# A change to a kernel

A Trainium2 kernel in raw Bass. Each change is traced through the code before it is run; then its result is given, and at the end why.

## The inputs

The reference program's inputs, by name, type and shape:

~~~text
x: float32 [6250, 256]
src: int32 [100000]
dst: int32 [100000]
edge_weight: float32 [100000]
L0_gnn_eps: float32 [1]
L0_gnn_W1: float32 [256, 256]
L0_gnn_b1: float32 [256]
L0_gnn_g1: float32 [256]
L0_gnn_be1: float32 [256]
L0_gnn_W2: float32 [256, 256]
L0_gnn_b2: float32 [256]
L0_gnn_g2: float32 [256]
L0_gnn_be2: float32 [256]
L0_ffn_Wr: float32 [256, 8]
L0_ffn_br: float32 [8]
L0_ffn_ln_g: float32 [8, 256]
L0_ffn_ln_b: float32 [8, 256]
L0_ffn_W1: float32 [8, 256, 1024]
L0_ffn_b1: float32 [8, 1024]
L0_ffn_W2: float32 [8, 1024, 256]
L0_ffn_b2: float32 [8, 256]
L1_gnn_c1_w1: float32 [256, 256]
L1_gnn_c1_b1: float32 [256]
L1_gnn_c1_w2: float32 [256, 256]
L1_gnn_c1_b2: float32 [256]
L1_gnn_c1_g: float32 [256]
L1_gnn_c1_b: float32 [256]
L1_gnn_bn1_g: float32 [256]
L1_gnn_bn1_b: float32 [256]
L1_gnn_c2_w1: float32 [256, 256]
L1_gnn_c2_b1: float32 [256]
L1_gnn_c2_w2: float32 [256, 256]
L1_gnn_c2_b2: float32 [256]
L1_gnn_c2_g: float32 [256]
L1_gnn_c2_b: float32 [256]
L1_gnn_bn2_g: float32 [256]
L1_gnn_bn2_b: float32 [256]
L1_ffn_sW1: float32 [256, 256]
L1_ffn_sb1: float32 [256]
L1_ffn_sW2: float32 [256, 128]
L1_ffn_sb2: float32 [128]
L1_ffn_sW3: float32 [128, 256]
L1_ffn_sb3: float32 [256]
L1_ffn_eW1: float32 [4, 256, 128]
L1_ffn_eb1: float32 [4, 128]
L1_ffn_eW2: float32 [4, 128, 64]
L1_ffn_eb2: float32 [4, 64]
L1_ffn_eW3: float32 [4, 64, 256]
L1_ffn_eb3: float32 [4, 256]
L1_ffn_gW: float32 [256, 4]
L1_ffn_gb: float32 [4]
~~~

## The kernel

This version passes the check below. Parts that the changes do not touch are left out, as marked.

~~~python
from contextlib import ExitStack
import numpy as np
import concourse.bass as bass
from concourse import mybir
F32 = mybir.dt.float32
I32 = mybir.dt.int32
I16 = mybir.dt.int16
BF16 = mybir.dt.bfloat16
ALU = mybir.AluOpType
ACT = mybir.ActivationFunctionType
AX = mybir.AxisListType
P = 128
# ... lines 13 to 15 left out
NB = 50
# ... lines 17 to 22 left out
SRC, DST, WEIGHT = range(3)
# ... lines 24 to 58 left out
KC = NA * G
STREAMS = ((0, 2), (1, 4), (4, 6))
CUTS = (0, NEAR, NEAR + HALF, NA)
NEAR_LOOPS, FAR_LOOPS = NEAR // 2, HALF
TOP = max(t0 + w for t0, w in STREAMS)
# ... lines 64 to 66 left out
ZW = 800
# ... lines 68 to 103 left out
def pair_rows(c, s):
    t0, w = STREAMS[s]
    return c.pair_dram[s][0:NB * P * w, :].rearrange("(p n) d -> p (n d)", p=P)
# ... lines 107 to 118 left out
def add_pairs(pool, c, f, n, r, k, before):
# ... lines 120 to 128 left out
    pool.indirect_dma_start(c.pair_dram[1 + s], bass.IndirectOffsetOnAxis(ap=goal[:, j:j + 1], axis=0),
# ... lines 130 to 139 left out
def prepare(nc, c, a):
    def run(block, sb, sem):
# ... lines 142 to 166 left out
        def _(sp):
# ... lines 168 to 180 left out
            sp.dma_start(c.eps[:], a["L0_gnn_eps"][None, :].to_broadcast([P, 1])).then_inc(c.eps_in, 16)
# ... lines 182 to 193 left out
        def _(act):
            act.wait_ge(zero_made, 1)
            act.copy(c.zeros, zero[:, 0:1].to_broadcast([P, ZERO])).then_inc(blank, 1)
            act.wait_ge(blank, 1)
            act.wait_ge(c.x_in[1], 16 * (X_PART // 4))
            for k in range(1, COPIES):
                act.dma_start(c.sum_dram[k].rearrange("(p n r) d -> p n (r d)", p=P, r=ZERO // D),
                              c.zeros[:, None, :].to_broadcast([P, SUM_ROWS * D // P // ZERO, ZERO])).then_inc(c.blanked[k], 16)
            act.dma_start(c.sum_dram[0][NB * P:SUM_ROWS, :], c.zeros[:, 0:D]).then_inc(c.blanked[0], 16)
        @block.gpsimd
        def _(pool):
# ... lines 205 to 222 left out
            pool.memset(high[:], float(P * STREAMS[0][1] - 1)).then_inc(bounds_set, 1)
            pool.wait_ge(bounds_set, 2)
            ends = [(t0 * P, (t0 + w) * P - 1) for t0, w in STREAMS[1:]] + [(-1, N)]
# ... lines 226 to 251 left out
        def _(dve):
# ... lines 253 to 267 left out
            keys = turned[DST].rearrange("r (h e) -> r h e", h=2)
            dve.tensor_reduce(range_f[:, :, 0], keys, AX.X, ALU.min).then_inc(v, 1)
            dve.tensor_reduce(range_f[:, :, 1], keys, AX.X, ALU.max).then_inc(v, 1)
# ... lines 271 to 282 left out
            for h in range(2):
                tt(range_rows[:, 0:NG * 2].rearrange("k (h r w) -> k h r w", h=2, w=2)[:, h],
                   range_f[:, h, None, :].to_broadcast([GR, GR, 2]), c.ident[0:GR, 0:GR, None].to_broadcast([GR, GR, 2]), ALU.mult).then_inc(v, 1)
# ... lines 286 to 323 left out
def load_lane(eng, c, g, h):
    eng.dma_start(lanes_of(c, h), c.src_dram[bass.ds(g * GE, GE)][None, :].to_broadcast([P, GE])).then_inc(c.lane_in[h], 16)
def scattered_sum(nc, c, a):
# ... lines 327 to 329 left out
    def run(block, sb, sem):
# ... lines 331 to 366 left out
        keys, local, weight, other_key = [af[:, at + i * KC:at + (i + 1) * KC] for i in range(4)]
# ... lines 368 to 378 left out
        blank_rows = af[:, at:at + ZW]
        assert at + ZW <= PROW
# ... lines 381 to 385 left out
        keys_set, keys_turned, keys_copied, half_made, key_out, rows_blank = (
            sem(n) for n in ("keys_set", "keys_turned", "keys_copied", "half_made", "key_out", "rows_blank"))
# ... lines 388 to 391 left out
        DW = STREAMS[0][1]
# ... lines 393 to 397 left out
        DENSE_STEPS = 5
        DENSE_FROM = NJ - NJ // DENSE_STEPS
        assert DW * P == D and NJ % DENSE_STEPS == 0 and DENSE_FROM > NEAR_LOOPS + 1
        near_ready, near_free, far_out = ([sem(f"{n}{r}") for r in range(2)] for n in ("near_ready", "near_free", "far_out"))
        near_added, near_clear, near_blanked = sem("near_added"), sem("near_clear"), sem("near_blanked")
# ... lines 403 to 411 left out
                return LOOPS * UN + h
            at = nc.s_assert_within(first + i, 0, LOOPS - (h > 0), skip_runtime_bounds_check_because=ROUNDS_OR_NONE)
            return at * UN + h
        def tiles_of(eng, g, n):
            _, ends = nc.values_load_multi_w_load_instructions(
                c.dst_ranges[0:1, bass.ds(g * 2, n * 2)], engines=[eng], min_val=0, max_val=FULL + 1,
                skip_runtime_bounds_check_because=CLAMPED)
            return [(nc.s_assert_within(ends[2 * u], 0, FULL, skip_runtime_bounds_check_because=CLAMPED), ends[2 * u + 1])
                    for u in range(n)]
        def within(b):
            return nc.s_assert_within(b, 0, FULL, skip_runtime_bounds_check_because=CLAMPED)
        def in_order(eng, first, ahead_of, now, after=lambda n: None, beside=lambda i, h, side: None, ranges=None):
            def tiles(i, n=UN):
                return tiles_of(ranges, group_at(first, i, 1) - 1, n)
            def step(i, h, ends):
                nxt = ends[h + 1] if h + 1 < len(ends) else None
                ahead_of(i + (h + 1) // UN, (h + 1) % UN, nxt)
                now(i, h, ends[h])
            left = loops_left(eng)
            ends = tiles(0, UN + 1)
            ahead_of(0, 0, ends[0])
            for h in range(UN):
                step(0, h, ends)
                after(h + 1)
                beside(0, h, "keys")
            for lo, hi, side in ((1, NEAR_LOOPS + 1, "both"), (NEAR_LOOPS + 1, DENSE_FROM, "far"), (DENSE_FROM, NJ, "dense")):
                with eng.Fori(lo, hi) as i:
                    ends = tiles(i, UN + 1)
                    for h in range(UN):
                        step(i, h, ends)
                        beside(i, h, side)
            with eng.Fori(NJ, left) as i:
                ends = tiles(i, UN + 1)
                for h in range(UN):
                    step(i, h, ends)
            ends = tiles_of(ranges, LOOPS * UN, TAIL)
            for h in range(TAIL):
                if h + 1 < TAIL:
                    ahead_of(left, h + 1, ends[h + 1], LOOPS * UN + h + 1)
                now(left, h, ends[h], LOOPS * UN + h)
        def side_groups(i, side):
            near = [(0, r, (i - 1) * 2 + r, r * 3) for r in range(2)]
            far = [(1, r, (i - 1) * 2 + (NEAR + r), 1 + r * 3) for r in range(2)]
            return {"both": near + far, "far": far, "dense": far, "keys": []}[side]
        assert FAR_LOOPS == NJ - 1 and NEAR == 2 * NEAR_LOOPS and HALF == FAR_LOOPS and 2 * FAR_LOOPS == NA - NEAR
        @block.sync
        def _(sp):
            first = first_loop(sp)
            def lane(i, h):
                take(sp, lane_free[h % LR])
                load_lane(sp, c, group_at(first, i, h), h)
            for h in range(LR):
                load_lane(sp, c, first * UN + h, h)
            load_w(sp, c, 0, a["L0_gnn_W1"])
            load_w(sp, c, 1, a["L0_gnn_W2"])
            sp.dma_start(c.router_w[:], a["L0_ffn_Wr"].rearrange("(k p) n -> p k n", p=P)).then_inc(c.router_in, 16)
            sp.dma_start(c.router_b[:], a["L0_ffn_br"][None, :].to_broadcast([P, E8])).then_inc(c.router_in, 16)
            def key_lane(r, g):
                take(sp, key_lane_free[r])
                sp.dma_start(key_lanes[r], c.key_dram[bass.ds(g * GE, GE)][None, :].to_broadcast([P, GE])).then_inc(key_lane_in[r], 16)
            def blank_pairs(i, s, per, n):
                sp.dma_start(pair_rows(c, s)[:, bass.ds((i * per + n) * ZW, ZW)], blank_rows).then_inc(pairs_blanked, 16)
            def both(i, blank=None, start=0):
                for h in range(start, UN):
                    lane(i, h)
                    if h == 1:
                        key_lane(0, (i - 1) * 2)
                    if h == 2:
                        key_lane(1, (i - 1) * 2 + NEAR)
                    if h == 4:
                        key_lane(0, (i - 1) * 2 + 1)
                    if h == 5:
                        key_lane(1, (i - 1) * 2 + (NEAR + 1))
                    if blank is not None and h < 5:
                        s = 1 + h % 2 if h < 4 else 2
                        blank_pairs(blank, s, 1 + s, h // 2)
            def load_matrix(i, h):
                b, r = (i - DENSE_FROM) * DENSE_STEPS + h, h % 2
                take(sp, matrix_free[r])
                sp.dma_start(matrix[r], pair_rows(c, 0)[:, bass.ds(b * 2 * D, 2 * D)]).then_inc(matrix_in[r], 16)
# ... lines 492 to 499 stand in the diff
                        key_lane(1, (i - 1) * 2 + (NEAR + 1))
            for h in range(LR, UN):
                lane(0, h)
            for h in range(LR):
                lane(1, h)
            sp.wait_ge(half_made, 1)
# ... lines 506 to 515 stand in the diff
                if s:
                    sp.dma_start(c.pair_dram[s][NB * P * w:, :], blank_rows[:, 0:P]).then_inc(pairs_blanked, 16)
            both(1, start=LR)
            BLANKS = NB * P // (2 * ZW) * 4
            assert BLANKS == 16 and 2 + BLANKS == NEAR_LOOPS and [w for t0, w in STREAMS[1:]] == [4, 6]
            with sp.Fori(2, NEAR_LOOPS) as i:
                both(i, blank=i - 2)
            both(NEAR_LOOPS)
            with sp.Fori(NEAR_LOOPS + 1, DENSE_FROM) as i:
                far(i)
            sp.wait_ge(near_added, 16 * NEAR * G)
            sp.wait_ge(begun[2], 16)
            with sp.Fori(DENSE_FROM, NJ) as i:
                far(i, dense=True)
            left = loops_left(sp)
            with sp.Fori(NJ, left) as i:
                for h in range(UN):
                    lane(i, h)
            for h in range(TAIL):
                lane(None, h)
            sp.wait_ge(cols, 1)
            for lo, w, at in ((0, KD, 0), (KD * E8, KD, KD), (2 * KD * E8, KH, 2 * KD)):
                sp.dma_start(c.expert_dram[:, :, at:at + w].rearrange("e p w -> p e w"),
                             c.pcol[:, P + lo:P + lo + E8 * w].rearrange("p (e w) -> p e w", w=w)).then_inc(record_out, 16)
            sp.wait_ge(record_out, 48)
            sp.wait_ge(pairs_blanked, 16 * (2 + 5 * BLANKS))
        @block.gpsimd
        def _(pool):
            def first_adds(h):
                take(pool, msg_ready[h % LR])
                for j in range(G):
                    at, n = h * G + j, h * G + j - COPIES
                    before = [w for w in range(at) if homes[w] == homes[at]]
                    if before:
                        pool.wait_ge(added[before[-1]], 16)
                    else:
                        pool.wait_ge(c.blanked[homes[at]], 16)
                    if n >= 0 and n not in before:
                        pool.wait_ge(added[n], 16)
                    if homes[at] == 0 and not before:
                        for w in begun:
                            pool.wait_ge(w, 16)
                    pool.sem_inc(msg_free[n // G % LR], 1)
                    pool.indirect_dma_start(c.sum_dram[homes[at]],
                                            bass.IndirectOffsetOnAxis(ap=idx[:, h % LR, j:j + 1], axis=0),
                                            msg[:, h % LR * G + j, :], None, compute_op=ALU.add).then_inc(added[at], 16)
            def near_add(i, n):
                r, j = n // G % 2, n % G
                done = (i - 1) * (2 * G) + n
                if j == 0:
                    take(pool, near_ready[r])
                if not isinstance(done, int) or done:
                    pool.wait_ge(near_added, done * 16)
                    pool.sem_inc(near_clear, 1)
                    if j == 0:
                        pool.sem_inc(near_free[1 - r], 1)
                if isinstance(done, int) and done == 0:
                    pool.wait_ge(near_blanked, 32)
                goals = near_rec[r][:, j // 2, 2 * P:REC].bitcast(I32)
                pool.indirect_dma_start(c.pair_dram[0], bass.IndirectOffsetOnAxis(ap=goals[:, j % 2:j % 2 + 1], axis=0),
                                        near_rec[r][:, j // 2, j % 2 * P:(j % 2 + 1) * P], None, compute_op=ALU.add).then_inc(near_added, 16)
            def add_rows(i, h, near=()):
                take(pool, msg_ready[h % LR])
                for j in range(G):
                    at, n = h * G + j, h * G + j - COPIES
                    if n >= 0:
                        pool.wait_ge(added[n], i * 16 + 16)
                    else:
                        pool.wait_ge(added[n + NS], i * 16)
                    pool.sem_inc(msg_free[n // G % LR], 1)
                    pool.indirect_dma_start(c.sum_dram[at % COPIES],
                                            bass.IndirectOffsetOnAxis(ap=idx[:, h % LR, j:j + 1], axis=0),
                                            msg[:, h % LR * G + j, :], None, compute_op=ALU.add).then_inc(added[at], 16)
                    if at % 3 == 2 and at // 3 in near:
                        near_add(i, at // 3 - 2)
            pool.wait_ge(grown_ready, 1)
            tiles, rows = first_rows[1]
            for t in tiles:
                ins = pool.tensor_scalar(rows[:, (t - tiles[0]) * D:(t - tiles[0] + 1) * D], c.X[:, t, :], grown[:, t:t + 1], None, ALU.mult)
            chain(pool, ins, spread)
# ... lines 596 to 606 left out
            with pool.Fori(NEAR_LOOPS + 2, left) as i:
                for h in range(UN):
                    add_rows(i, h)
            for h in range(TAIL):
                add_rows(left, h)
            pool.wait_ge(near_added, 16 * NEAR * G)
            for n in range(NS):
                pool.wait_ge(added[n], left * 16 + 16 * (n < TAIL * G))
        @block.scalar
        def _(act):
            def scale_mix(b, s):
                take(act, mixed[s])
                take(act, coef_free[s])
                chain(act, act.activation(coef[s], mix[s][:], ACT.Copy, scale=c.rstd[:, bass.ds(b, 1)]), small)
                act.sem_inc(coef_ready[s], 1)
                act.sem_inc(pick_free[s], 1)
                act.sem_inc(mix_free[s], 1)
            def ahead_of(i, h, ends, g=None):
                scale_mix(ends[0], h % 2)
            def now(i, h, ends, g=None):
                s, r = h % 2, h % LR
                lo, hi = ends
                with act.If(lo + 1 < hi):
                    with act.Fori(lo + 1, hi) as b:
                        scale_mix(within(b), 2)
                take(act, msg_free[r], G)
                take(act, goal_ready[r])
                act.copy(idx[:, r, :], goal[:, r, :])
                take(act, fetched[s])
                for q in range(2):
                    ins = act.activation(msg[:, r * G + q * 2:r * G + q * 2 + 2, :].rearrange("p j d -> p (j d)"), out[s][q][:], ACT.Copy)
                chain(act, ins, small)
                act.sem_inc(out_free[s], 1)
                act.sem_inc(same_free[r], 1)
                act.sem_inc(msg_ready[r], 1)
            def x_beside(i, h):
                if h == 0:
                    act.copy(x_rows[:], c.X[:, bass.ds(i * 2, 2), :]).then_inc(x_rows_ready, 1)
                if h == 2:
                    take(act, x_turned)
                    act.copy(x_cols[:], seven[:].rearrange("p (a n) -> p a n", n=P)).then_inc(x_cols_ready, 1)
                if h == 5:
                    take(act, x_summed)
                    act.copy(c.x_router[:, bass.ds(i * 2, 2), :], seven[:, 0:2 * E8].rearrange("p (t e) -> p t e", e=E8)).then_inc(x_read, 1)
            def side_beside(i, h, side):
                for kind, r, g, at in side_groups(i, side):
                    if at != h - 1:
                        continue
                    rec, b = (near_rec, far_rec)[kind][r], kind * 2 + r
                    take(act, side_mixed)
                    if kind:
                        take(act, far_out[r], 16)
                    else:
                        take(act, near_free[r])
                    act.copy(rec[:, :, 2 * P:REC].bitcast(I32), goal_key[:, b, :].rearrange("p (h j) -> p h j", h=2))
                    chain(act, act.copy(rec[:, :, 0:2 * P], mix[2][:].rearrange("p (h w) -> p h w", h=2)), small)
                    act.sem_inc(mix_free[2], 1)
                    act.sem_inc(key_free[kind], 1)
                    act.sem_inc(goal_free[b], 1)
                    if kind:
                        act.dma_start(c.rec_dram[bass.ds(g - NEAR, 1)].rearrange("a h p w -> p (a h) w"), rec).then_inc(far_out[r], 16)
                    else:
                        act.sem_inc(near_ready[r], 1)
            def dense_beside(i, h):
                if h > 0:
                    b, r = (i - DENSE_FROM) * DENSE_STEPS + (h - 1), (h - 1) % 2
                    take(act, multiplied)
                    take(act, product_out[r], 16)
                    chain(act, act.copy(product[r], mix[2][:]), small)
                    act.sem_inc(mix_free[2], 1)
                    act.dma_start(c.near_dram[0:NB * P, :].rearrange("(p t) d -> p (t d)", t=NB)[:, bass.ds(b * 2 * D, 2 * D)], product[r]
                                  ).then_inc(product_out[r], 16)
                if h < DENSE_STEPS:
                    take(act, flipped)
                    for d in range(DW):
                        ins = act.activation(upright[h % 2][:, d * BLK:(d + 1) * BLK], mix[2][:, d * BLK:(d + 1) * BLK], ACT.Copy,
                                             scale=c.rstd[:, d:d + 1])
                    chain(act, ins, small)
                    act.sem_inc(mix_free[2], 1)
                    act.sem_inc(matrix_free[h % 2], 1)
# ... lines 687 to 700 stand in the diff
                    ins = act.activation(rows[:, (t - tiles[0]) * D:(t - tiles[0] + 1) * D], c.X[:, t, :], ACT.Copy, scale=grown[:, t:t + 1])
                chain(act, ins, small)
                act.dma_start(sums_at(tiles), rows[:, 0:len(tiles) * D]).then_inc(begun[n], 16)
            act.wait_ge(mean_ready[0], 1)
            centre(act, early)
            act.wait_ge(mean_ready[1], 1)
            centre(act, late_act)
            root(act, go, done, c.rstd)
            for s in range(3):
                act.sem_inc(coef_free[s], 1)
            for r in range(LR - 1):
                act.sem_inc(msg_free[r], G)
            if COPIES < G:
                act.sem_inc(msg_free[LR - 1], G - COPIES)
            take(act, scaled)
            act.wait_ge(centred, NB)
            act.wait_ge(grown_ready, 1)
            first_sum(2)
            for r in range(2):
                act.sem_inc(far_out[r], 16)
                act.sem_inc(near_free[r], 1)
                act.sem_inc(product_out[r], 16)
                act.sem_inc(matrix_free[r], 1)
            def first_ready():
                tiles, rows = first_rows[0]
                take(act, rows_scaled)
                act.dma_start(sums_at(tiles), rows[:, 0:len(tiles) * D]).then_inc(begun[0], 16)
            def fourth_sum():
                for k in range(COPIES):
                    act.wait_ge(c.blanked[k], 16)
                first_sum(3)
            in_order(act, first_loop(act), ahead_of, now, lambda n: (first_ready(), fourth_sum()) if n == 1 else None, beside=beside, ranges=mybir.EngineType.Activation)
            act.wait_ge(x_read, 1)
            for r in range(2):
                take(act, far_out[r], 16)
                take(act, product_out[r], 16)
        @block.tensor
        def _(pe):
            def mix_picks(h, s):
                take(pe, pick_ready[s])
                take(pe, mix_free[s])
                for j in range(G):
                    mm = pe.matmul(mix[s][:, j * P:(j + 1) * P], picks[s][:, j, :], same[h % LR][:, j, :], start=True, stop=True)
                mm.then_inc(mixed[s], 1)
            def rows_of(b, s, p, first):
                take(pe, coef_ready[p])
                for j in range(G):
                    mm = pe.matmul(out[s][j // 2][:, j % 2 * D:(j % 2 + 1) * D], coef[p][:, j * P:(j + 1) * P], tile_at(c.X, b),
                                   start=(first and j % 2 == 0), stop=True, skip_group_check=True)
                mm.then_inc(coef_free[p], 1)
            def ahead_of(i, h, ends, g=None):
                mix_picks(h, h % 2)
            def now(i, h, ends, g=None):
                s = h % 2
                lo, hi = ends
                take(pe, out_free[s])
                rows_of(lo, s, s, True)
                with pe.If(lo + 1 < hi):
                    with pe.Fori(lo + 1, hi) as b:
                        mix_picks(h, 2)
                        rows_of(within(b), s, 2, False)
                pe.matmul(out[s][1][0:32, 2 * D - 1:2 * D], c.blank[:], c.blank[:, 0:1], start=False, stop=True,
                          skip_group_check=True).then_inc(fetched[s], 1)
            pe.wait_ge(c.par_in, 16 * len(c.pat))
            for w in range(2):
                pe.transpose(c.ps[7][:, w * P:w * P + P], c.prow[:, w, :], c.ident[:]).then_inc(par_turned, 1)
            def x_beside(i, h):
                if h == 1:
                    take(pe, x_rows_ready)
                    take(pe, x_read)
                    for q in range(2):
                        for k in range(KD):
                            mm = pe.transpose(seven[:, (q * KD + k) * P:(q * KD + k + 1) * P], x_rows[:, q, k * P:(k + 1) * P], c.ident[:])
                    mm.then_inc(x_turned, 1)
                if h == 4:
                    take(pe, x_cols_ready)
                    pe.wait_ge(c.router_in, 32)
                    for q in range(2):
                        for k in range(KD):
                            mm = pe.matmul(seven[:, q * E8:(q + 1) * E8], x_cols[:, q * KD + k, :], c.router_w[:, k, :],
                                           start=(k == 0), stop=(k == KD - 1))
                    mm.then_inc(x_summed, 1)
            def side_beside(i, h, side):
                for kind, r, g, at in side_groups(i, side):
                    if at != h - 1:
                        continue
                    take(pe, side_ready[kind])
                    take(pe, mix_free[2])
                    for j in range(G):
                        mm = pe.matmul(mix[2][:, j * P:(j + 1) * P], same_key[kind][:, j, :], key_picks[kind][:, j, :], start=True, stop=True)
                    mm.then_inc(side_mixed, 1)
            def dense_beside(h):
                if h > 0:
                    r = (h - 1) % 2
                    take(pe, upright_ready[r])
                    take(pe, mix_free[2])
                    for q in range(2):
                        for d in range(DW):
                            mm = pe.matmul(mix[2][:, q * D:(q + 1) * D], upright[r][:, d * BLK + q * P:d * BLK + (q + 1) * P], c.X[:, d, :],
                                           start=(q == 0 and d == 0), stop=True, skip_group_check=True)
                    mm.then_inc(multiplied, 1)
                if h < DENSE_STEPS:
                    r = h % 2
                    take(pe, matrix_in[r], 16)
                    take(pe, mix_free[2])
                    for q in range(2):
                        for d in range(DW):
                            mm = pe.transpose(mix[2][:, d * BLK + q * P:d * BLK + (q + 1) * P], matrix[r][:, (q * DW + d) * P:(q * DW + d + 1) * P], c.ident[:])
# ... lines 809 to 817 stand in the diff
                    for b in range(3):
                        mm = pe.transpose(mix[2][0:KT, b * P:(b + 1) * P], keys[:, b * KT:(b + 1) * KT], c.ident[:])
                    mm.then_inc(keys_turned, 1)
            pe.wait_ge(cols, 1)
            pe.wait_ge(centred, NB)
            in_order(pe, first_loop(pe), ahead_of, now, beside=beside, ranges=mybir.EngineType.PE)
        @block.vector
        def _(dve):
            tt, ts = dve.tensor_tensor, dve.tensor_scalar
            first = first_loop(dve)
            def lane_firsts(i, h, g):
                r = h % LR
                lane = lanes_of(c, h)
                dve.wait_ge(c.lane_in[h], i * 16 + 16)
                take(dve, same_free[r])
                for j in range(G):
                    ins = dve.scalar_tensor_tensor(same[r][:, j, :], lane[:, j * P:(j + 1) * P], c.edges[:, SRC, bass.ds(g * G + j, 1)],
                                                   c.not_after[:], ALU.is_equal, ALU.mult, accum_out=seen[:, j:j + 1])
                chain(dve, ins, v)
                dve.sem_inc(lane_free[r], 1)
                chain(dve, dve.scalar_tensor_tensor(moved[:], seen[:], 1.5, c.other[:, bass.ds(g * G, G)], ALU.is_gt, ALU.mult), v)
                tt(goal[:, r, :], moved[:], c.row_of[:, bass.ds(g * G, G)], ALU.add).then_inc(goal_ready[r], 1)
            def pick(g, s, key):
                for j in range(G):
                    ins = ts(picks[s][:, j, :], c.iota[:], key(j), c.edges[:, WEIGHT, bass.ds(g * G + j, 1)], ALU.is_equal, ALU.mult)
                ins.then_inc(pick_ready[s], 1)
            def ahead_of(i, h, ends, g=None):
                g = group_at(first, i, h) if g is None else g
                lane_firsts(i, h, g)
                take(dve, pick_free[h % 2])
                pick(g, h % 2, lambda j: c.edges[:, DST, bass.ds(g * G + j, 1)])
            def now(i, h, ends, g=None):
                g = group_at(first, i, h) if g is None else g
                lo, hi = ends
                with dve.If(lo + 1 < hi):
                    with dve.Fori(lo + 1, hi) as b:
                        skip = nc.s_assert_within(b - lo, 1, FULL, skip_runtime_bounds_check_because=CLAMPED)
                        take(dve, pick_free[2])
                        chain(dve, ts(rest[:], c.edges[:, DST, bass.ds(g * G, G)], c.first[:, bass.ds(skip, 1)], None, ALU.subtract), v)
                        pick(g, 2, lambda j: rest[:, j:j + 1])
            def columns(t, s):
                return t[:, CUTS[s] * G:CUTS[s + 1] * G]
            def keys_first():
                firsts = c.dst_ranges[:, 0:2 * NA].rearrange("p (g w) -> p g w", w=2)[:, :, 0]
                by_group = lambda t: t.rearrange("p (g t) -> p g t", t=G)
                chain(dve, dve.tensor_copy(first_tile[:], firsts), v)
                chain(dve, dve.scalar_tensor_tensor(by_group(absolute), bcast(first_tile[:], G), float(P), by_group(c.edges[:, DST, 0:KC]),
                                                    ALU.mult, ALU.add), v)
                chain(dve, dve.tensor_copy(tile_i[:], absolute), v)
                chain(dve, ts(tile_i[:], tile_i[:], P.bit_length() - 1, None, ALU.logical_shift_right), v)
                chain(dve, dve.tensor_copy(tile_f[:], tile_i[:]), v)
            def keys_second():
                for s, (t0, w) in enumerate(STREAMS):
                    ts(columns(tile_f, s), columns(tile_f, s), float(t0), float(t0 + w - 1), ALU.max, ALU.min).then_inc(v, 1)
                    ts(spare_key[:, s:s + 1], c.node[:, 0:1], float(NB * P * w - MID), None, ALU.add).then_inc(v, 1)
                take(dve, v, 6)
                chain(dve, dve.scalar_tensor_tensor(local, tile_f[:], -float(P), absolute, ALU.mult, ALU.add), v)
                for s, (t0, w) in enumerate(STREAMS):
                    ts(columns(tile_f, s), columns(tile_f, s), -float(t0 + MID), None, ALU.add).then_inc(v, 1)
                take(dve, v, 3)
                for s, (t0, w) in enumerate(STREAMS):
                    dve.scalar_tensor_tensor(columns(keys, s), columns(c.row_of, s), float(w), columns(tile_f, s), ALU.mult, ALU.add).then_inc(v, 1)
                take(dve, v, 3)
                for s in range(3):
                    ts(columns(other_key, s), columns(keys, s), -1.0, spare_key[:, s:s + 1], ALU.mult, ALU.add).then_inc(v, 1)
                ts(weight, c.edges[:, WEIGHT, 0:KC], c.inside[:, 0:1], None, ALU.mult).then_inc(v, 1)
                take(dve, v, 4)
                dve.sem_inc(keys_set, 1)
            def keys_third():
                take(dve, keys_copied)
                dve.tensor_copy(key_half[0:KT], key_turned[0:KT, :].rearrange("c (b p) -> c b p", b=3)).then_inc(half_made, 1)
                for b in begun:
                    dve.wait_ge(b, 16)
                dve.memset(blank_rows, 0.0).then_inc(rows_blank, 1)
            def side_prepare(kind, r, g):
                b = kind * 2 + r
                take(dve, key_lane_in[kind], 16)
                take(dve, key_free[kind])
                for j in range(G):
                    ins = dve.scalar_tensor_tensor(same_key[kind][:, j, :], key_lanes[kind][:, j * P:(j + 1) * P], keys[:, bass.ds(g * G + j, 1)],
# ... lines 898 to 902 left out
                dve.scalar_tensor_tensor(goal_key[:, b, :], moved_key[:], float(MID), keys[:, bass.ds(g * G, G)], ALU.add, ALU.add)
# ... lines 904 to 907 left out
            def beside(i, h, side):
                for kind, r, g, at in side_groups(i, side):
                    if at == h:
                        side_prepare(kind, r, g)
                if side == "keys" and h == 1:
                    keys_first()
                if side == "keys" and h == 2:
                    keys_second()
                if side == "keys" and h == 5:
# ... lines 917 to 995 left out
def segment_sum(nc, c, edges, take_from, add_to, ranges, next_slot, next_w):
    def run(block, sb, sem):
# ... lines 998 to 1004 left out
        WA = [w * P for t0, w in STREAMS]
# ... lines 1006 to 1025 left out
        def _(sp):
            def step(t, d):
# ... lines 1028 to 1030 left out
                for s in range(len(STREAMS)):
                    sp.dma_start(step_rows[d][:, at:at + WA[s]], pair_rows(c, s)[:, bass.ds(t * WA[s], WA[s])]).then_inc(step_in[d], 16)
# ... lines 1033 to 1077 left out
        def _(pe):
# ... lines 1079 to 1104 left out
            assert STREAMS == ((0, 2), (1, 4), (4, 6)) and 1 <= LEFT <= RING and PER % DS == 0
# ... lines 1106 to 1120 left out
        def _(dve):
            def matrices(h, skip, s):
                cols = c.iota[:][:, None, :].to_broadcast([P, G, P])
                keys = edge[:, h, add_to, :][:, :, None].to_broadcast([P, G, P])
                if skip is None:
                    ins = dve.tensor_tensor(hot[:, s], cols, keys, ALU.is_equal)
                else:
                    ins = dve.scalar_tensor_tensor(hot[:, s], cols, c.first[:, bass.ds(skip, 1)], keys, ALU.add, ALU.is_equal)
# ... lines 1129 to 1541 left out
def message_rows(nc, c, w, w_ready, b_dram, from_x):
    def run(block, sb, sem):
# ... lines 1544 to 1553 left out
        def _(sp):
            sp.dma_start(bias[:], b_dram[None, :].to_broadcast([P, D])).then_inc(w_in, 16)
# ... lines 1556 to 1624 left out
def bcast(ap, n):
    return ap[:, :, None].to_broadcast([ap.shape[0], ap.shape[1], n])
def token_rows(c):
    return c.x_dram[SPARE:SPARE + TOKEN_ROWS, :].rearrange("(p t) d -> p (t d)", t=NB)
def router(nc, c):
    HB, HR = 5, 3
    XC = 10
    def run(block, sb, sem):
# ... lines 1633 to 1714 left out
        def _(dve):
# ... lines 1716 to 1724 left out
            chain(dve, tt(logit, bcast(old_mean[:], ne), c.ps[0][:, None, 0:ne].to_broadcast([P, NB, ne]), ALU.mult), v)
            chain(dve, tt(logit, logit, c.x_router[:], ALU.add), v)
            chain(dve, tt(logit, logit, bcast(c.rstd[:], ne), ALU.mult), v)
            chain(dve, tt(logit, logit, c.router_b[:, None, :].to_broadcast([P, NB, ne]), ALU.add), v)
# ... lines 1729 to 1783 left out
            chain(dve, tt(pos, pos, base[:, None, :].to_broadcast([P, NB, E8]), ALU.add), v)
# ... lines 1785 to 1801 left out
            for q in range(n2 // HB):
# ... lines 1803 to 1805 left out
                tt(hot_slot[r], c.iota[:][:, None, :].to_broadcast([P, HB, P]), bcast(both(lane)[:, at], P), ALU.is_equal)
# ... lines 1807 to 1824 left out
def expert_ffn(nc, c, a):
# ... lines 1826 to 1829 left out
    def run(block, sb, sem):
# ... lines 1831 to 1843 left out
        turn, ph, py = c.ps[0], c.ps[1:1 + HB], c.ps[1 + HB:3 + HB]
# ... lines 1845 to 1855 left out
        def _(sp):
            def load(i, s, wait):
# ... lines 1858 to 1868 left out
                sp.dma_start(b2[s], one(a["L0_ffn_b2"]).to_broadcast([P, D])).then_inc(slot_in[s], 16)
# ... lines 1870 to 2030 left out
def combine_message(nc, c, w, w_ready, b_dram):
    PARTS = ((0, 6), (6, 16), (16, 26), (26, 38), (38, 50))
    def run(block, sb, sem):
# ... lines 2034 to 2051 left out
        def _(sp):
            for n, (lo, hi) in enumerate(PARTS):
                sp.dma_start(flat(c.X)[:, lo * D:hi * D], token_rows(c)[:, lo * D:hi * D]).then_inc(rows_in[n], 16)
                if n == 1:
                    sp.dma_start(bias[:], b_dram[None, :].to_broadcast([P, D])).then_inc(b_in, 16)
# ... lines 2057 to 2147 left out
        def _(dve):
# ... lines 2149 to 2152 left out
            def windows_first():
# ... lines 2154 to 2161 left out
                for h in range(2):
                    dve.tensor_tensor(window_rows.rearrange("k (h r w) -> k h r w", h=2, w=2)[:, h],
                                      count_f[:, h, None, :].to_broadcast([GR, GR, 2]),
                                      c.ident[0:GR, 0:GR, None].to_broadcast([GR, GR, 2]), ALU.mult).then_inc(v, 1)
# ... lines 2166 to 2212 left out
def last_rows_and_mlp(nc, c, a, out_dram):
    ne, W = EN, 2 * max(hi - lo for lo, hi in TAIL_PARTS)
    def run(block, sb, sem):
# ... lines 2216 to 2250 left out
        def _(sp):
            sp.dma_start(wr[:], a["L1_ffn_gW"].rearrange("(k p) n -> p k n", p=P)).then_inc(w_in, 16)
            sp.dma_start(br[:], a["L1_ffn_gb"][None, :].to_broadcast([P, ne])).then_inc(w_in, 16)
            for view, source in loads:
                sp.dma_start(view, source).then_inc(mlp_in, 16)
            for e in range(EN):
                sp.dma_start(bias3[e], a["L1_ffn_eb3"][e:e + 1, :].to_broadcast([P, D])).then_inc(bias_in, 16)
            sp.dma_start(bias3[EN], a["L1_ffn_sb3"][None, :].to_broadcast([P, D])).then_inc(bias_in, 16)
# ... lines 2259 to 2300 left out
        def _(act):
# ... lines 2302 to 2344 left out
            def spread_gates(j):
# ... lines 2346 to 2348 left out
                act.copy(gate_rows.rearrange("p q (e h) -> p q e h", h=EH2),
                         c.gate[:, j * 2:j * 2 + 2, 0:ne][:, :, :, None].to_broadcast([P, 2, ne, EH2])).then_inc(gate_spread, 1)
# ... lines 2351 to 2505 left out
        def _(dve):
# ... lines 2507 to 2521 left out
            def step(kind, b):
                if kind == "list":
                    take(dve, list_turned)
                    chain(dve, tt(logit[:, b * 2:b * 2 + 2, :], list_at(b).rearrange("p (t e) -> p t e", e=ne),
                                  br[:][:, None, :].to_broadcast([P, 2, ne]), ALU.add), v_dve)
# ... lines 2527 to 2603 left out
            chain(dve, tt(logit[:, 0:2 * head, :], up[1][:, 0:2 * head * ne].rearrange("p (t e) -> p t e", e=ne),
                          br[:][:, None, :].to_broadcast([P, 2 * head, ne]), ALU.add), v_dve)
# ... lines 2606 to 2632 left out
def build(nc, a, out_dram):
# ... lines 2634 to 2655 left out
    c.pair_dram = [nc.dram_tensor(f"pair_sums{s}", (NB * P * w + P, P), F32).ap() for s, (t0, w) in enumerate(STREAMS)]
# ... lines 2657 to 2717 left out
~~~

## The check

Each version is built for the chip and then run in the instruction-level simulator with its race detector on. The run must end, and the outputs must be finite and agree with the reference within bounds. A version can fail by a data race, a semaphore race, a deadlock, NaN or inf, wrong values, a read of memory that it has not written, or a refusal by the build. The simulator fills memory that was never written with NaN and refuses most reads of bytes that still belong to an earlier tile.

## Change 1, to the kernel above

~~~diff
--- before.py
+++ after.py
@@ -492,8 +492,10 @@
             def far(i, dense=False):
                 for h in range(UN):
                     lane(i, h)
-                    if dense and h < DENSE_STEPS:
-                        load_matrix(i, h)
+                    if dense and h >= 2:
+                        load_matrix(i, h - 2)
+                if dense:
+                    load_matrix(i, DENSE_STEPS - 1)
                     if h == 2:
                         key_lane(1, (i - 1) * 2 + NEAR)
                     if h == 5:
@@ -506,10 +508,6 @@
             sp.dma_start(c.key_dram.rearrange("(b c p) -> c b p", b=3, c=KT), key_half[0:KT]).then_inc(key_out, 16)
             sp.wait_ge(key_out, 16)
             sp.wait_ge(rows_blank, 1)
-            near_rows = NB * P * STREAMS[0][1]
-            sp.dma_start(pair_rows(c, 0).rearrange("p (n r) -> p n r", r=ZW),
-                         blank_rows[:, None, :].to_broadcast([P, near_rows // ZW, ZW])).then_inc(near_blanked, 16)
-            sp.dma_start(c.pair_dram[0][near_rows:, :], blank_rows[:, 0:P]).then_inc(near_blanked, 16)
             key_lane(0, 0)
             key_lane(1, NEAR)
             for s, (t0, w) in enumerate(STREAMS):
@@ -687,14 +685,20 @@
                     act.sem_inc(upright_ready[h % 2], 1)
             def beside(i, h, side):
                 x_beside(i, h)
-                side_beside(i, h, side)
                 if side == "dense":
                     dense_beside(i, h)
+                side_beside(i, h, side)
                 if side == "keys" and h == 3:
                     take(act, keys_turned)
                     chain(act, act.copy(key_turned[0:KT, :], mix[2][0:KT, 0:3 * P]), small)
                     act.sem_inc(mix_free[2], 1)
                     act.sem_inc(keys_copied, 1)
+                if side == "keys" and h == 5:
+                    near_rows = NB * P * STREAMS[0][1]
+                    act.wait_ge(rows_blank, 1)
+                    act.dma_start(pair_rows(c, 0).rearrange("p (n r) -> p n r", r=ZW),
+                                  blank_rows[:, None, :].to_broadcast([P, near_rows // ZW, ZW])).then_inc(near_blanked, 16)
+                    act.dma_start(c.pair_dram[0][near_rows:, :], blank_rows[:, 0:P]).then_inc(near_blanked, 16)
             def first_sum(n):
                 tiles, rows = first_rows[n]
                 for t in tiles:
@@ -809,9 +813,9 @@
                     mm.then_inc(flipped, 1)
             def beside(i, h, side):
                 x_beside(i, h)
-                side_beside(i, h, side)
                 if side == "dense":
                     dense_beside(h)
+                side_beside(i, h, side)
                 if side == "keys" and h == 3:
                     take(pe, keys_set)
                     take(pe, mix_free[2])
~~~

### Trace

1. The hunks in order.
 - Sync `far`: moves `load_matrix` two lanes later and adds `if dense:` with a last `load_matrix`. Touches `matrix[r]`, `matrix_in`, `matrix_free`, and the nesting of the two `key_lane(1, ...)` calls (`key_lanes[1]`, `key_lane_in[1]`, `key_lane_free[1]`).
 - Sync: removes two DMAs that blank `pair_dram[0]` and increment `near_blanked`.
 - Scalar `beside`: `side_beside` moves after `dense_beside`; the two blanking DMAs appear at side "keys", h == 5, after a wait on `rows_blank`.
 - Tensor `beside`: the same swap, on bank `mix[2]`.

2. Trip length. `key_lane` is called at `h == 5`, and `dense_beside` handles step h - 1 for `DENSE_STEPS = 5` steps, so step 4 is finished at h = 5. The lanes h = 0..5 fit `UN` = 6. The constant's own line is left out, but the nesting argument in step 4 does not need it exactly.

3. Matrix indices in the new `far(i, dense=True)`. For h = 2, 3, 4, 5 the calls are `load_matrix(i, 0)` to `load_matrix(i, 3)`; after the loop comes `load_matrix(i, 4)`. All five steps are loaded in order, with r = 0, 1, 0, 1, 0 as the tensor engine consumes them. Does the delay block anything? PE at dense h = 0 needs matrix 0, which sync issues after `lane(i, 2)`. That lane needs only a lane slot freed `LR` lanes earlier, which the vector engine frees without waiting for matrix 0 of this trip. The matrix shift alone closes.

4. Nesting of the key loads. After the edit the text reads `if dense:` at the level of the `for`, followed one level deeper by `load_matrix(i, DENSE_STEPS - 1)`, then at that same deeper level the unchanged lines `if h == 2:` and `if h == 5:`. In the old text that level was the body of `for h in range(UN)`. Now it is the body of `if dense:`, outside the loop. So:
 - `far(i)` with `dense=False` issues six lanes and no `key_lane` at all.
 - `far(i, dense=True)` evaluates the tests once with the loop's last h, 5: the first is false, the second true, so one load instead of two.
 Python accepts this, since h is bound after the loop. There is no build error here.

5. Who needs those loads? `side_prepare(kind, r, g)` on the vector engine begins `take(dve, key_lane_in[kind], 16)`. `side_groups` returns `far` for sides "both", "far" and "dense": two entries with kind 1, at h = 1 and h = 4. In "far" trips the vector engine therefore still takes `key_lane_in[1]` twice per trip.
 The only printed increments of that semaphore are in `key_lane`, by 16 per call.

6. Count by trips. Before the far loop, sync makes `key_lane(1, NEAR)` for trip 1's first far group, then `both(1, start=LR)`, `both(i)` for 2..NEAR_LOOPS-1 and `both(NEAR_LOOPS)`. Each full `both` makes two kind-1 calls, at h == 2 and h == 5. The separate initial `key_lane(1, NEAR)` stands in for trip 1's h == 2 call, which fits a start beyond 2. The supply up to there is 2 per trip for trips 1..NEAR_LOOPS, exactly the vector engine's use in the "both" trips. With `BLANKS == 16 and 2 + BLANKS == NEAR_LOOPS`, that is 18 trips and 36 loads.
 Could a surplus load serve the next trip? The passing code needs 2·FAR_LOOPS = 2(NJ - 1) takes over i = 1..NJ-1 and makes 2 per trip, so no surplus exists.

7. First starving trip: i = NEAR_LOOPS + 1 = 19. `assert ... DENSE_FROM > NEAR_LOOPS + 1` makes the loop `Fori(NEAR_LOOPS + 1, DENSE_FROM)` non-empty, so trip 19 is a plain "far" trip. At h = 1 the vector engine reaches `side_prepare(1, 0, 36 + NEAR)` and takes 16 from `key_lane_in[1]`, which is drained.
 Can sync run ahead to the dense trips and supply one? `lane` does `take(sp, lane_free[h % LR])`, and `lane_free` is incremented only in `lane_firsts`, on the stalled vector engine. Sync can fill at most the free lane slots, then blocks. The first load after that would be at the end of the first dense trip, at least one complete far trip later. No engine can supply the count.

8. Effects on others: PE waits in `take(pe, side_ready[1])` or on picks, scalar on `side_mixed`, gpsimd on `msg_ready`. All depend on the vector queue, which the Trainium skill describes as strict FIFO, so nothing passes the stuck take. This is a permanent stall.

9. Blanking moved to the scalar queue. `rows_blank` is raised by the vector engine's `keys_third` after `keys_copied` and all of `begun`. Scalar raises `keys_copied` at h = 3 and issues its own `begun` DMAs before h = 5: `first_sum(2)` before `in_order`, and `first_ready` and `fourth_sum` at n == 1. The gpsimd part of `begun` is not behind scalar's h = 5. So could scalar block the memset it waits for? The vector call site is under `side == "keys" and h == 5`, whose body is left out; by the printed lines scalar has given it everything by then. No cycle is shown.
 Operands: SBUF source with a broadcast, DRAM destination, plain DMA from the scalar queue, which is HWDGE and legal. Both DMAs add 16 and gpsimd waits for `near_blanked` at 32, the full sum, so the accumulates follow landed zeros. The skill's warning about accumulates beside another write of the same bytes is met by that wait.

10. Swap of `dense_beside` and `side_beside`. In PE's `beside` the uses of `mix[2]` at step h become multiply of h - 1, transpose of h, then the side product. Scalar drains in the same order: `multiplied`, `flipped`, `side_mixed`. Each PE group takes `mix_free[2]` and each scalar drain returns it. The order agrees on both engines, so the swap does not cross and the bank is never shared.
 `upright_ready` for step h - 1 is raised by scalar one step earlier, before PE's multiply needs it. This closes.

11. Weighing. The matrix shift, the blanking move and the swap hold on the printed lines. The indentation in `far` removes every far key load from the plain far trips, and the stall at trip NEAR_LOOPS + 1, h = 1 is certain on every schedule and comes before any dense trip. No earlier race is visible. The forecast is a hang, with the vector engine waiting on `key_lane_in[1]` and sync on `lane_free`.

Verdict before the run: it deadlocks (chance of passing: 3 in 100).

### Result

The version deadlocked.

~~~text
DeadlockException: Deadlock detected!
simulate(): machine quiescent with 5 timeline(s) still parked — deadlock:
  Core 0: DVE waits for SP, SP waits for DVE.
  The program has branches, so an instruction said to be still to come may never run.
  Core 0: DVE is stuck at I-9558 (EventSemaphore, just before kernel.py:901): scattered_sum321_key_lane_in1 (Sem212) is 0 and must be >= 16. SP I-861 (DMACopy, kernel.py:471) would add 16, but comes 35 instructions after I-737, where SP is stuck.
  Core 0: SP is stuck at I-737 (EventSemaphore, just before kernel.py:325): scattered_sum321_lane_free0 (Sem121) is 0 and must be >= 1. DVE I-9613 (EventSemaphore, just before kernel.py:842) would add 1, but comes 26 instructions after I-9558, where DVE is stuck; 6 more instructions would add to it.
  Core 0: ACT is stuck at I-3046 (EventSemaphore, just before kernel.py:618): scattered_sum321_mixed1 (Sem137) is 0 and must be >= 1. PE I-5380 (Matmult, kernel.py:747) adds 1 on each pass of its loop, and PE is stuck in that loop at I-5494; 10 more instructions would add to it.
  Core 0: PL is stuck at I-1567 (EventSemaphore, just before kernel.py:584): scattered_sum321_msg_ready2 (Sem154) is 0 and must be >= 1. ACT I-3099 (EventSemaphore, just before kernel.py:645) would add 1, but comes 33 instructions after I-3046, where ACT is stuck; 6 more instructions would add to it.
  ... the rest is left out
~~~

## Trying a fix

Steps 4 to 7 found it. DVE's wait on `key_lane_in1` (0, must be >= 16) is the starved far take; SP's `lane_free0` wait closes the cycle. The repair must return both `key_lane(1, ...)` tests to the lane loop and keep the last matrix load after it.

~~~diff
--- before.py
+++ after.py
@@ -495,10 +495,10 @@
                     if dense and h >= 2:
                         load_matrix(i, h - 2)
-                if dense:
-                    load_matrix(i, DENSE_STEPS - 1)
                     if h == 2:
                         key_lane(1, (i - 1) * 2 + NEAR)
                     if h == 5:
                         key_lane(1, (i - 1) * 2 + (NEAR + 1))
+                if dense:
+                    load_matrix(i, DENSE_STEPS - 1)
             for h in range(LR, UN):
                 lane(0, h)
~~~

Every far trip again supplies two key loads for its two takes, and a dense trip loads matrices 0 to 4 once each. The risk is a key load queued behind a `matrix_free` wait: the load at h = 5 needs only scalar's dense step 1, which precedes the vector engine's far work at h = 4. The moved blanking and the swapped drains, never reached in full before, also appear ordered, so a pass is likely. Chance of passing: 88 in 100.

The patched version passed the check.

The run confirms that the patch cures the fault: the version ends with every check met, though it was not run on a chip. It gives up no part of the change. No hunk was tested alone. The forecast's "never reached in full before" is true of the swapped drains but false of the moved blanking: that ran at `side == "keys" and h == 5`, long before trip 19, where the failing version stopped.

## Why change 1 failed

The deciding rule comes from the code: each take of 16 on `key_lane_in[1]` needs one `key_lane` DMA. Before the change, both calls stood in the body of `for h in range(UN)`, so every far trip made them, dense or not. A chip would hang as well; the Trainium skill's page on debugging hangs names an unsatisfiable set of semaphore waits as a cause.

The trace in hindsight. The forecast before the first run was right. Steps 4 to 7 decided it, and their 18 trips and 36 loads recount correctly. Step 8 is false in "scalar on `side_mixed`": the message has ACT on `mixed1`. With DVE stopped at h = 1, the picks for h = 3 are never made, so `mix_picks(3, 1)` cannot finish and ACT stops in `scale_mix` before reaching that wait. The `msg_ready2` wait of PL agrees with step 8. The `UN` = 6 of step 2 rests on a left-out line, as step 4's last h of 5 does; step 9 left the vector engine's `h == 5` body unseen. The patched version keeps the moved blanking, the `beside` swap and the late matrix loads, and its pass settles the doubt of step 9 for the simulator.

To carry over. When a new `if` is inserted above unchanged lines inside a loop body, check which block those lines now belong to, and recount the DMA increments per trip against the takes in each kind of trip.
